# A change to a kernel

A Trainium2 kernel in raw Bass. Each change is traced through the code before it is run; then its result is given, and at the end why.

## The inputs

The reference program's inputs, by name, type and shape:

~~~text
L0_attn_hidden_states: float32 [4, 1024, 256]
L0_attn_w_q: float32 [64, 256]
L0_attn_w_k: float32 [64, 256]
L0_attn_w_v: float32 [64, 256]
L0_attn_w_o: float32 [256, 64]
L0_attn_gate: float32 [1]
L0_attn_memory: float32 [64, 64]
L0_attn_memory_norm: float32 [64]
L0_ffn_gate_w: float32 [2, 256]
L0_ffn_w1: float32 [2, 256, 1024]
L0_ffn_b1: float32 [2, 1024]
L0_ffn_w2: float32 [2, 1024, 256]
L0_ffn_b2: float32 [2, 256]
L0_ffn_sw1: float32 [256, 1024]
L0_ffn_sb1: float32 [1024]
L0_ffn_sw2: float32 [1024, 256]
L0_ffn_sb2: float32 [256]
L0_c: float32 [4, 256]
L0_wmod: float32 [256, 1536]
L1_attn_W_qkv: float32 [256, 768]
L1_attn_b_qkv: float32 [768]
L1_attn_W_out: float32 [256, 256]
L1_attn_b_out: float32 [256]
L1_ffn_router_w: float32 [256, 16]
L1_ffn_router_b: float32 [16]
L1_ffn_w_gate: float32 [16, 256, 352]
L1_ffn_w_up: float32 [16, 256, 352]
L1_ffn_w_down: float32 [16, 352, 256]
L1_ffn_sw_gate: float32 [256, 352]
L1_ffn_sw_up: float32 [256, 352]
L1_ffn_sw_down: float32 [352, 256]
L1_c: float32 [4, 256]
L1_wmod: float32 [256, 1536]
~~~

## The kernel

This version passes the check below. Parts that the changes do not touch are left out, as marked.

~~~python
from contextlib import ExitStack
import concourse.bass as bass
from concourse import mybir
F32 = mybir.dt.float32
F32R = mybir.dt.float32r
BF16 = mybir.dt.bfloat16
U32 = mybir.dt.uint32
ALU = mybir.AluOpType
ACT = mybir.ActivationFunctionType
AX = mybir.AxisListType
P = 128
B, S, D = 4, 1024, 256
# ... lines 13 to 15 left out
NT = B * NC
# ... lines 17 to 21 left out
WIN, STEP = 64, 32
# ... lines 23 to 26 left out
SLOTS = E1 * CAP
# ... lines 28 to 31 left out
NSLOT = SLOTS // P
# ... lines 33 to 95 left out
def mod_columns(pe, o, wm, scb, tiles):
    for i, jt in enumerate(tiles):
# ... lines 98 to 101 left out
def mod_rows(pe, Y, wm, scb, j, m):
    for b in range(B):
        for t_ in range(T2):
            ins = pe.matmul(Y[0:m, b // 2, (b % 2) * D:(b % 2 + 1) * D], scb[:, b, t_:t_ + 1].to_broadcast([P, m]),
# ... lines 106 to 127 left out
        ins = v.bn_stats(ln.st[:, b, :], x[:, b, c, 0:D])
# ... lines 129 to 131 left out
        ins = v.bn_aggr(ln.mv[:, b, :], ln.st[:, b, :])
# ... lines 133 to 149 left out
        ins = v.tensor_scalar(xn[:, b, :], x[:, b, c, 0:D], ln.mv[:, b, 0:1], ln.y[:, b:b + 1], ALU.subtract, ALU.mult)
# ... lines 151 to 159 left out
def modulate(act, dst, X, mod, scale, shift):
    for b in range(B):
        for t in range(T2):
            ins = act.activation(dst[:, t, b * P:(b + 1) * P], X[:, t, b * P:(b + 1) * P], ACT.Identity,
                                 bias=mod[:, shift, t, b:b + 1], scale=mod[:, scale, t, b:b + 1])
# ... lines 165 to 169 left out
def layer0(nc, sb, sem, a, k, X, Y, dram):
    with ExitStack() as s:
# ... lines 172 to 202 left out
        place, down_place = t("place", [P, NT]), t("down_place", [P, NT])
# ... lines 204 to 234 left out
        for e in range(3):
# ... lines 236 to 240 left out
            for g in range(T2):
                hs = slice(g * HT0 // 2, (g + 1) * HT0 // 2)
# ... lines 243 to 254 left out
        G = Steps("mhalf ident0 ident causal0 causalf tri0 tri trib causal zerob onesb ipos place")
# ... lines 256 to 258 left out
        an, av, ap, aa, at = sems("norma_vec", "attn_vec", "norma_pool", "attn_act", "attn_pe")
# ... lines 260 to 270 left out
        FA = Steps([n for i in range(HT0) for n in (f"relu{i}", f"hi{i}")])
# ... lines 272 to 282 left out
        bs = [slice(b * P, (b + 1) * P) for b in range(B)]
        aug = [slice(b * (DM + 1), (b + 1) * (DM + 1)) for b in range(B)]
        dm = [slice(b * DM, (b + 1) * DM) for b in range(B)]
# ... lines 286 to 293 left out
        def _(sp):
# ... lines 295 to 309 left out
            sp.wait_ge(at, AT(NC - 1, "state"))
# ... lines 311 to 329 left out
        def _(pool):
# ... lines 331 to 368 left out
            pool.tensor_copy(place[:], ipos[:]).then_inc(sp_, 1)
# ... lines 370 to 394 left out
        def _(act):
# ... lines 396 to 398 left out
            def xn_a(c):
                act.wait_ge(an, AN(c, "nb"))
                reach(act, at, AT(c - 1, "v"))
                for b in range(B):
                    ins = act.activation(xa[:, b], x[:, b, c, 0:D], ACT.Identity, bias=lna.nb[:, b:b + 1], scale=lna.y[:, b:b + 1])
                ins.then_inc(aa, 1)
            def h_a(c):
                act.wait_ge(at, AT(c, "xT"))
                modulate(act, hT, X, mod, 1, 0).then_inc(aa, 1)
            def sigma_a(c):
                act.wait_ge(at, AT(c, "qk"))
                reach(act, at, AT(c - 1, "state"))
                act.activation(ex[:], X[:, 3], ACT.Relu, scale=-1.0).then_inc(aa, 1)
                act.activation(sg[:], X[:, 3], ACT.Relu).then_inc(aa, 1)
                act.wait_ge(aa, AA(c, "neg"))
                act.activation(ex[:], ex[:], ACT.Exp, scale=-1.0).then_inc(aa, 1)
            def v_a(c):
                act.wait_ge(at, AT(c, "v"))
                act.wait_ge(sv, SV(0, "vones"))
                reach(act, at, AT(c - 1, "state"))
# ... lines 419 to 425 left out
            def xn_b(c):
# ... lines 427 to 429 left out
                for b in range(B):
                    ins = act.activation(hB[:, b], x[:, b, c, 0:D], ACT.Identity, bias=lnb.nb[:, b:b + 1], scale=lnb.y[:, b:b + 1])
# ... lines 432 to 469 left out
            act.activation(gv[:, 0:1], gcol[:], ACT.Exp, scale=-1.0).then_inc(sa, 1)
# ... lines 471 to 530 left out
        def _(v):
# ... lines 532 to 554 left out
            def scores(c):
                v.wait_ge(at, AT(c, "scores"))
                reach(v, at, AT(c - 1, "state"))
                if c == 0:
                    v.wait_ge(sp_, G(0, "causal"))
                v.tensor_tensor(amask, X[:, 3].rearrange("p (b q) -> p b q", b=B), causal.unsqueeze(1).to_broadcast([P, B, P]), ALU.mult).then_inc(av, 1)
                v.wait_ge(at, AT(c, "kT"))
                v.tensor_copy(ktok, X[:, 2, B * DM:2 * B * DM].rearrange("p (b d) -> p b d", b=B)).then_inc(av, 1)
            def combine(c):
                v.wait_ge(at, AT(c, "state"))
# ... lines 565 to 579 left out
                v.tensor_tensor(memn[:], mem[:, :, 0:DM], rd[:, 0, :].unsqueeze(2).to_broadcast([P, B, DM]), ALU.mult).then_inc(av, 1)
                reach(v, bt, BT(c - 1, "combT"))
                v.tensor_tensor(comb[:], loc[:, :, 0:DM], rd[:, 1, :].unsqueeze(2).to_broadcast([P, B, DM]), ALU.mult).then_inc(av, 1)
# ... lines 583 to 631 left out
            def low_b(c):
                for t_ in range(T2):
                    v.wait_ge(ba, BA(c, f"hi{t_}"))
                    v.tensor_tensor(hS[:, 1, t_], X[:, t_], hS[:, 0, t_].bitcast(F32), ALU.subtract).then_inc(bv, 1)
            def slot_b(c):
                j = slice(B * c, B * c + B)
# ... lines 638 to 640 left out
                v.tensor_tensor(slotf[:], place[:, j], X[:, 3, RANK:RANK + B], ALU.subtract).then_inc(sv_slot, 1)
# ... lines 642 to 644 left out
                if c == NC - 1:
# ... lines 646 to 648 left out
                    v.tensor_tensor(zslot[:], place[:, 0:1], n0f[:], ALU.add).then_inc(endv, 1)
                    v.wait_ge(av, AV(c, "comb"))
                    v.memset(zrow, 0.0).then_inc(endv, 1)
            def lo(c, i):
                v.wait_ge(fa, FA(c, f"hi{i}"))
# ... lines 654 to 690 left out
            v.tensor_tensor(wog[:], garow, woT.unsqueeze(1).to_broadcast([DM, B, D]), ALU.mult).then_inc(sv, 1)
            v.wait_ge(sp_, G(0, "place"))
            v.tensor_scalar(down_place[:], place[:], -1.0, float(S0 - 1), ALU.mult, ALU.add).then_inc(sv, 1)
            for c in TURNS:
                for i in range(HT0):
                    if isF(c if i else c - 1):
                        lo(c if i else c - 1, (i - 1) % HT0)
# ... lines 698 to 738 left out
            lo(NC - 1, HT0 - 1)
# ... lines 740 to 780 left out
        def _(pe):
            def turn_a(c):
# ... lines 783 to 789 left out
                ins.then_inc(at, 1)
            def qk_a(c):
# ... lines 792 to 798 left out
                ins.then_inc(at, 1)
            def v_a(c):
# ... lines 801 to 807 left out
                ins.then_inc(at, 1)
            def scores_a(c):
# ... lines 810 to 812 left out
                ins.then_inc(at, 1)
# ... lines 814 to 816 left out
                ins.then_inc(at, 1)
            def values_a(c):
# ... lines 819 to 825 left out
                ins.then_inc(at, 1)
# ... lines 827 to 829 left out
                ins.then_inc(at, 1)
# ... lines 831 to 833 left out
                ins.then_inc(at, 1)
# ... lines 835 to 863 left out
            def up(c, i):
# ... lines 865 to 873 left out
                cols = slice(i * P, (i + 1) * P)
# ... lines 875 to 916 left out
            for c in TURNS:
                for i in range(HT0):
# ... lines 919 to 947 left out
                    if c == NC - 2 and i == 5:
                        pe.wait_ge(low_w, NW)
                        pe.wait_ge(ba, BA(NC - 1, "combT"))
                        for o in range(2):
                            for h in range(HT0):
                                for j in range(2):
                                    ins = pe.matmul(X[:, 2, o * D:(o + 1) * D], rb1[:, o, h:h + 1].to_broadcast([P, P]), rw2[:, o, h, j].bitcast(F32),
# ... lines 955 to 1022 left out
def layer1_attention(nc, sb, sem, a, k, w, X, Y, dram, shared):
    with ExitStack() as s:
# ... lines 1025 to 1059 left out
        WV = Steps("lo hm par0 par1 gahalf gaabs ga wog bog gbhalf gbabs gb")
        WA, WT_ = Steps("hi sb cb"), Steps("ga gb sb cb")
# ... lines 1062 to 1065 left out
        PV, PA = Steps("even scores max sub sum recip prob pair0 pair1 pairsT attT"), Steps("exp diag")
        OV, OA, OT = Steps("zT z x"), Steps("zpairs"), Steps("z out")
        FV = Steps(LN_VEC + "scale h logits top topi kept".split())
# ... lines 1069 to 1085 left out
        def _(sp):
# ... lines 1087 to 1109 left out
            for b in range(B):
                sp.dma_start(dram["tokens"][b * S:(b + 1) * S, D:2 * D].rearrange("(c p) d -> p c d", p=P),
                             k["gbrow"][:, b:b + 1].to_broadcast([P, NC, D])).then_inc(gates_out, 16)
# ... lines 1113 to 1167 left out
        def _(act):
            def norm(c):
                act.wait_ge(nt, NT_(c, "xT"))
                for b in range(B):
                    for t_ in range(T2):
                        ins = act.activation(hT[:, t_, b, bass.ds(c * P, P)], Y[:, t_, b * P:(b + 1) * P], ACT.Identity,
                                             bias=mod[:, 0, t_, b:b + 1], scale=mod[:, 1, t_, b:b + 1])
# ... lines 1175 to 1185 left out
            def pairs(c):
                act.wait_ge(st, ST(c, "scores"))
                reach(act, pv, PV(c - 1, "scores"))
                for q in range(4):
                    part = slice(32 * q, 32 * q + 32)
                    ins = act.copy(raw[part], X[part].rearrange("p b (r n) -> p (b r) n", n=P)[:, :, part])
# ... lines 1192 to 1198 left out
            def exp(c):
                act.wait_ge(pv, PV(c, "sub"))
                act.activation(ex[:], sc[:], ACT.Exp, scale=HD ** -0.5).then_inc(pa, 1)
# ... lines 1202 to 1244 left out
        def _(v):
# ... lines 1246 to 1260 left out
            v.wait_ge(wa, WA(0, "hi"))
            v.tensor_tensor(w["qkvl"][:], qkv[:], w["qkvh"][:].bitcast(F32), ALU.subtract).then_inc(wv, 1)
            v.wait_ge(na, NA(1, "h"))
            def window(c):
                for i, first in ((0, STEP), (1, 0)):
                    v.wait_ge(sa, SA(c, f"win{i}"))
                    cols = slice(i * WIN, (i + 1) * WIN)
                    hi, lo = (win[:, j, :, :, cols].rearrange("p t b n -> p (t b) n") for j in range(2))
                    v.tensor_tensor(lo, hT[:].rearrange("p t b n -> p (t b) n")[:, :, bass.ds(c * WIN + first, WIN)],
                                    hi.bitcast(F32), ALU.subtract).then_inc(sv, 1)
            def projections(c):
                v.wait_ge(st, ST(c, "qk"))
                v.tensor_tensor(qk[:], X[:], w["bqk"][:].unsqueeze(1).to_broadcast([P, B, 2 * D]), ALU.add).then_inc(sv, 1)
            def less_max(c):
# ... lines 1275 to 1281 left out
                v.tensor_tensor(sc[:], sc[:], mx[:].unsqueeze(2).to_broadcast([P, R, HD]), ALU.subtract).then_inc(pv, 1)
            def softmax(c):
                v.wait_ge(pa, PA(c, "exp"))
                v.reduce_sum(sm[:], ex[:], AX.X).then_inc(pv, 1)
                v.wait_ge(pv, PV(c, "sum"))
                v.reciprocal(sm[:], sm[:]).then_inc(pv, 1)
                v.wait_ge(pv, PV(c, "recip"))
                v.tensor_tensor(ex[:], ex[:], sm[:].unsqueeze(2).to_broadcast([P, R, HD]), ALU.mult).then_inc(pv, 1)
# ... lines 1290 to 1311 left out
            def normed(c):
                norm_vector(v, lnf, fv, FV, c, x, xnf, fp, FP(c, "pow"), fv, FV(c - 1, "scale"))
            def modulated(c):
# ... lines 1315 to 1317 left out
                v.wait_ge(fv, FV(c, "scale"))
                v.tensor_tensor(h[:], h[:], w["sb"][:], ALU.add).then_inc(fv, 1)
            def logits(c):
                v.wait_ge(ft, FT_(c, "logits"))
                reach(v, fv, FV(c - 1, "kept"))
                v.tensor_tensor(lg[:], Y[:, 2, 0:B * E1].rearrange("p (b e) -> p b e", b=B),
                                w["rb"][:].unsqueeze(1).to_broadcast([P, B, E1]), ALU.add).then_inc(fv, 1)
# ... lines 1325 to 1348 left out
            for g in range(T2):
                ins = v.tensor_tensor(w["wog"][:, :, g, :], garow[:], wout[:, g:g + 1, :].to_broadcast([P, B, D]), ALU.mult)
            ins.then_inc(wv, 1)
            v.tensor_tensor(w["bog"][:], garow[:], bout[:].unsqueeze(1).to_broadcast([P, B, D]), ALU.mult).then_inc(wv, 1)
# ... lines 1353 to 1386 left out
        def _(pe):
            bs = [slice(b * P, (b + 1) * P) for b in range(B)]
# ... lines 1389 to 1410 left out
            def scores(c):
                pe.wait_ge(sv, SV(c, "qk"))
                for b in range(B):
                    for wi in range(2):
                        part = slice(WIN * (1 - wi), WIN * (2 - wi))
                        for g in range(T2):
                            r = 2 * (b % 2) + g
                            ins = pe.matmul(X[:, 2 * wi + b // 2, r * P:(r + 1) * P], qk[part, b, g * P:(g + 1) * P],
                                            qk[part, b, D + g * P:D + (g + 1) * P], start=True, stop=True)
                ins.then_inc(st, 1)
            def values(c):
                pe.wait_ge(sa, SA(c, "pairs"))
                for g in range(T2):
                    for t_ in range(T2):
                        cols = slice(2 * D + g * P, 2 * D + (g + 1) * P)
# ... lines 1426 to 1490 left out
class Unit:
    def __init__(self, u):
        self.u, self.pair, self.q, self.r = u, u // 2, u % 2, u % NBUF
    def next(self):
        return Unit(self.u + 1)
    def last(self):
        return Unit(self.u - 1)
class Swiglu:
    PRE_A, PRE_V, PRE_T = ["hin0", "hin1"], ["hin0", "hin1"], ["turn0", "turn1"]
    MAIN_A = [f"{n}{f}" for f in range(3) for n in ("silu", "hi")]
    MAIN_V = [f"{n}{f}" for f in range(3) for n in ("mul", "lo")]
# ... lines 1502 to 1516 left out
    def run(self, turn, first, end):
        first(Unit(0))
        for u in range(self.units):
            turn(Unit(u), u + 1 < self.units, u > 0)
        end(Unit(self.units - 1))
# ... lines 1522 to 1530 left out
    def gate_up(self, pe, un, f, wg, wu):
# ... lines 1532 to 1534 left out
        for base, wt, name in ((0, wg, "gate"), (2, wu, "up")):
# ... lines 1536 to 1544 left out
            for hf, (n0, n) in enumerate(self.halves):
# ... lines 1546 to 1549 left out
    def down(self, pe, un, wd):
        pe.wait_ge(self.main_v, self.MV(un.u, "lo2"))
        for j in range(self.tiles):
# ... lines 1553 to 1556 left out
            for f, (_, m) in enumerate(FT):
                rows = slice(j * P, (j + 1) * P)
# ... lines 1559 to 1570 left out
        return ap.rearrange("p (h n) -> p h n", h=len(self.halves))
    def silu(self, act, un, f, between=lambda: None):
        m = FT[f][1]
        act.wait_ge(self.main_t, self.MT(un.u, f"gate{f}"))
        reach(act, self.main_v, self.MV(un.u - 1, f"mul{f}"))
        act.activation(self.split(self.sil[0:m, f, :]), self.psum(0, m), ACT.Silu).then_inc(self.main_a, 1)
        between()
        act.wait_ge(self.main_v, self.MV(un.u, f"mul{f}"))
        reach(act, self.down_t, self.DN(un.u - 2, f"tile{self.tiles - 1}"))
        act.copy(self.acth[0:m, un.q, f, :], self.act[0:m, f, :]).then_inc(self.main_a, 1)
    def take_down(self, act, un, scale=None, free=None):
        for j in range(self.tiles):
            act.wait_ge(self.down_t, self.DN(un.u, f"tile{j}"))
            if j == 0 and free is not None:
                reach(act, *free)
            if scale is None:
                ins = act.copy(self.out[:, un.q, j, :], self.Y[:, 2 + j % 2, 0:D])
            else:
                ins = act.mul(self.out[:, un.q, j, :], self.Y[:, 2 + j % 2, 0:D], scale[:, j:j + 1])
            ins.then_inc(self.down_a, 1)
    def hin_lo(self, v, un, t):
        v.wait_ge(self.pre_a, self.PA(un.u, f"hin{t}"))
        n = self.tiles * P
        v.tensor_tensor(self.hin[:, un.q, 1, t, :], self.Y[:, 0:2].rearrange("p a n -> p (a n)")[:, 0:n],
                        self.hin[:, un.q, 0, t, :].bitcast(F32), ALU.subtract).then_inc(self.pre_v, 1)
    def mul(self, v, un, f, between=lambda: None):
        m = FT[f][1]
        v.wait_ge(self.main_t, self.MT(un.u, f"up{f}"))
        v.wait_ge(self.main_a, self.MA(un.u, f"silu{f}"))
        v.tensor_tensor(self.split(self.act[0:m, f, :]), self.psum(2, m), self.split(self.sil[0:m, f, :]), ALU.mult).then_inc(self.main_v, 1)
        between()
        v.wait_ge(self.main_a, self.MA(un.u, f"hi{f}"))
        v.tensor_tensor(self.actl[0:m, un.q, f, :], self.act[0:m, f, :], self.acth[0:m, un.q, f, :].bitcast(F32),
                        ALU.subtract).then_inc(self.main_v, 1)
def expert_inputs(sb, sem, s, k):
    near = sb("ew_rows", [P, 2, CAP // P, HROW], F32, s)
    far = k["x"][:].rearrange("p b c d -> p (b c d)")[:, 0:2 * (CAP // P) * HROW].rearrange("p (r j w) -> p r j w", r=2, w=HROW)
    return {
        "raw": sb("ew_raw", [P, 2, 2, T2, F1], F32, s), "rawd": sb("ew_rawd", [P, 2, 3, D], F32, s),
        "rows": [near[:, 0], near[:, 1], far[:, 0], far[:, 1]],
        "from": sb("ew_from", [P, NSLOT], U32, s), "to": sb("ew_to", [P, NSLOT], U32, s),
        "sums": sb("shared_sums", [P, 2, 4, D], F32, s), "stored": [sem(f"sw_stored{q}", s) for q in range(2)],
        "weights_in": [sem(f"ew_weights{q}", s) for q in range(2)], "rows_in": [sem(f"ew_rows{r}", s) for r in range(NBUF)],
    }
def load_expert_weights(sp, a, pre, un):
    q = un.q
    wd = a["L1_ffn_w_down"][un.u]
    for dst, src in (
        (pre["raw"][:, q, 0], a["L1_ffn_w_gate"][un.u].rearrange("(t p) n -> p t n", p=P)),
        (pre["raw"][:, q, 1], a["L1_ffn_w_up"][un.u].rearrange("(t p) n -> p t n", p=P)),
        (pre["rawd"][:, q, 0:2], wd[0:2 * P].rearrange("(t p) n -> p t n", p=P)),
        (pre["rawd"][0:F1 - 2 * P, q, 2], wd[2 * P:F1]),
    ):
        sp.dma_start(dst, src).then_inc(pre["weights_in"][q], 16)
def gather_expert_rows(pool, dram, pre, un):
    for j in range(CAP // P):
        n = un.u * (CAP // P) + j
        pool.indirect_dma_start(pre["rows"][un.r][:, j, :], None, dram["tokens"], bass.IndirectOffsetOnAxis(pre["from"][:, n:n + 1], 0),
                                bounds_check=B * S - 1, oob_is_err=False).then_inc(pre["rows_in"][un.r], 16)
def shared_and_routing(nc, sb, sem, a, k, X, Y, dram, shared, pre):
    with ExitStack() as s:
        t = lambda n, shape, dt=F32: sb(n, shape, dt, s)
        x = k["x"]
        sw = Swiglu(nc, sb, sem, s, "shared", X, Y, k["ident"], 4, [(0, 4 * P)], 2 * B, pre["sums"])
        raw, rawd, loads = shared["raw"], shared["rawd"], shared["loads"]
        wg = (t("sw_gh", [P, T2, F1], F32R), t("sw_gl", [P, T2, F1], F32R))
        wu = (t("sw_uh", [P, T2, F1], F32R), t("sw_ul", [P, T2, F1], F32R))
        wd = (t("sw_dh", [P, 3, D], F32R), t("sw_dl", [P, 3, D], F32R))
        rows = t("sw_rows", [P, 2, 4, D])
        NK = 2
        tri, onesb = t("tri", [P, P], BF16), t("onesb", [P, P], BF16)
        trif = t("trif", [P, P])
        ie, ief, lane = t("ie", [P, P], U32), t("ief", [P, E1]), t("lane", [P, P], BF16)
        pn, pnf, tn, tnf = t("pn", [P, 1], U32), t("pnf", [P, 1]), t("tn", [P, NT], U32), t("tnf", [P, NT])
        ti = t("ti", [P, NK, NT])
        one_hot, prod = t("one_hot", [P, NK, NT, E1]), t("prod", [P, NK, NT, E1])
        lg, ex = prod[:, 0], t("ex", [P, NT, E1])
        cnt = t("cnt", [P, NT * E1], BF16)
        keep, tot, incl = t("keep", [P, E1, NT]), t("tot", [P, E1, NT]), t("incl", [P, E1, NT])
        before = t("before", [P, NT, E1])
# ... lines 1651 to 1659 stand in the diff
        BS = Steps("gated whole")
        MX, tail = Steps("gated whole"), sem("sw_mixed_last", s)
        wts_a, wts_v, rt_v, rt_a, rt_t, rt_p = (sem(n, s) for n in ("sw_split_act", "sw_split_vec", "slots_vec", "slots_act", "slots_pe", "slots_pool"))
# ... lines 1663 to 1669 stand in the diff
        block = s.enter_context(nc.Block())
        half = lambda un: x[:, un.pair, 4 * un.q:4 * un.q + 4, :]
        lgt = k["logits"][:].rearrange("p b c e -> p (b c) e")
        top = k["top"][:].rearrange("p b c e -> p (b c) e")
        topi = k["topi"][:].rearrange("p b c e -> p (b c) e")
        @block.sync
        def _(sp):
            def load(un):
                reach(sp, base, BS(un.u - 2, "whole"))
                sp.dma_start(rows[:, un.q], dram["tokens"][un.u * 4 * P:(un.u + 1) * 4 * P, 0:D].rearrange("(j p) d -> p j d", p=P)).then_inc(rows_in[un.q], 16)
            def first(un):
                load(un)
                load(un.next())
                for q in range(2):
                    load_expert_weights(sp, a, pre, Unit(q))
            def turn(un, after, before_):
                if un.u + 2 < 2 * B:
                    load(Unit(un.u + 2))
                if before_:
                    store(un.last())
            def store_last(un):
                sp.wait_ge(tail, 2 * 4)
                send(un)
            def store(un):
                sp.wait_ge(mixed, MX(un.u, "whole"))
                send(un)
            def send(un):
                sp.dma_start(dram["out"][un.u * 4 * P:(un.u + 1) * 4 * P].rearrange("(j p) d -> p j d", p=P), sw.out[:, un.q]).then_inc(stored[un.q], 16)
            sw.eng = sp
            sw.run(turn, first, store_last)
        @block.gpsimd
        def _(pool):
            pool.memset(trif[:], 1.0).then_inc(rt_p, 1)
            pool.wait_ge(rt_p, RP(0, "tri0"))
            pool.affine_select(out=trif[:], in_=trif[:], compare_op=ALU.is_ge, fill=0.0, base=-1,
                               pattern=[[1, P]], channel_multiplier=-1).then_inc(rt_p, 1)
            pool.iota(ie[:], pattern=[[1, P]], base=0, channel_multiplier=0).then_inc(rt_p, 1)
            pool.iota(pn[:], pattern=[[0, 1]], base=1, channel_multiplier=1).then_inc(rt_p, 1)
            pool.iota(tn[:], pattern=[[P, NT]], base=0, channel_multiplier=0).then_inc(rt_p, 1)
            def keep_base(un):
                pool.wait_ge(sw.pre_t, sw.PT(un.u, "turn1"))
                pool.tensor_tensor(rows[:, un.q], rows[:, un.q], k["gbrow"][:, un.pair:un.pair + 1, :].to_broadcast([P, 4, D]), ALU.mult).then_inc(base, 1)
                pool.wait_ge(base, BS(un.u, "gated"))
                pool.tensor_tensor(half(un), half(un), rows[:, un.q], ALU.add).then_inc(base, 1)
            for u in range(6):
                keep_base(Unit(u))
            pool.wait_ge(rt_v, RV(0, "from"))
            pool.wait_ge(picks_out, 16)
            gather_expert_rows(pool, dram, pre, Unit(0))
            keep_base(Unit(6))
            gather_expert_rows(pool, dram, pre, Unit(1))
            keep_base(Unit(7))
        @block.scalar
        def _(act):
            act.wait_ge(loads, 16 * 4)
            for i, (dst, src) in enumerate(((wg[0][:], raw[:, 0]), (wu[0][:], raw[:, 1]), (wd[0][:, 0:2], rawd[:, 0:2]),
                                            (wd[0][0:F1 - 2 * P, 2], rawd[0:F1 - 2 * P, 2]))):
                act.copy(dst, src).then_inc(wts_a, 1)
            def first(un):
                for t_ in range(T2):
                    sw.hin_hi(act, un, t_)
                act.wait_ge(rt_v, RV(0, "gap"))
                act.activation(ex[:], lg[:], ACT.Exp).then_inc(rt_a, 1)
                act.activation(e2[:], e2[:], ACT.Exp).then_inc(rt_a, 1)
                act.wait_ge(rt_p, RP(0, "tri"))
                act.copy(tri[:], trif[:]).then_inc(rt_a, 1)
                act.activation(onesb[:], trif[:], ACT.Identity, bias=1.0, scale=0.0).then_inc(rt_a, 1)
            def turn(un, after, before_):
                sw.silu(act, un, 0)
                if after:
                    sw.hin_hi(act, un.next(), 0)
                if before_:
                    down(un.last())
                if un.u == 2:
                    act.wait_ge(rt_v, RV(0, "v0"))
                    act.dma_start(dram["tokens"][:, 2 * D:HROW].rearrange("(t p) w -> p t w", p=P), picks[:]).then_inc(picks_out, 16)
                sw.silu(act, un, 1)
                if after:
                    sw.hin_hi(act, un.next(), 1)
                sw.silu(act, un, 2)
            def down(un):
                sw.take_down(act, un, free=(stored[un.q], 16 * un.pair))
            sw.eng = act
            sw.run(turn, first, down)
        def did(ins):
            ins.then_inc(rt_v, 1)
        def route_pairs(v):
            bc = lambda ap: ap.unsqueeze(2).to_broadcast([P, NT, E1])
            v.wait_ge(rt_p, RP(0, "tn"))
            did(v.tensor_copy(lane[:], ie[:]))
            did(v.tensor_copy(pnf[:], pn[:]))
            did(v.tensor_copy(tnf[:], tn[:]))
            did(v.tensor_tensor(lg[:], lgt, top[:, :, 0:1].to_broadcast([P, NT, E1]), ALU.subtract))
            did(v.tensor_tensor(e2[:], top[:, :, 1], top[:, :, 0], ALU.subtract))
            did(v.tensor_copy(ti[:], topi[:, :, 0:NK].rearrange("p t k -> p k t")))
            v.tensor_copy(ief[:], ie[:, 0:E1])
            did(v.tensor_copy(picks[:, :, 2:4], topi[:, :, 0:NK]))
            v.wait_ge(rt_v, RV(0, "picked"))
            v.drain()
            for kk in range(NK):
                did(v.tensor_tensor(one_hot[:, kk], ief[:].unsqueeze(1).to_broadcast([P, NT, E1]), bc(ti[:, kk]), ALU.is_equal))
            v.wait_ge(rt_v, RV(0, "oh1"))
            did(v.tensor_tensor(cnt[:].rearrange("p (t e) -> p t e", e=E1), one_hot[:, 0], one_hot[:, 1], ALU.add))
            did(v.memset(keep[:], 1.0))
            v.wait_ge(rt_v, RV(0, "keep1"))
            did(v.memset(keep[:, :, 0:1], 0.0))
        def route_tiles_before(v):
            v.wait_ge(rt_t, RT(0, "count"))
            did(v.tensor_copy(tot[:], Y[:, 3, 0:NT * E1].rearrange("p (t e) -> p e t", e=E1)))
            v.wait_ge(rt_v, RV(0, "tot"))
            flat = lambda ap: ap.rearrange("p e t -> p (e t)")
            did(v.tensor_tensor_scan(flat(incl[:]), flat(keep[:]), flat(tot[:]), 0.0, ALU.mult, ALU.add))
            v.wait_ge(rt_v, RV(0, "scan"))
            did(v.tensor_tensor(incl[:], incl[:], tot[:], ALU.subtract))
            v.wait_ge(rt_v, RV(0, "excl"))
            did(v.tensor_tensor(before[:], Y[:, 2, 0:NT * E1].rearrange("p (t e) -> p t e", e=E1), incl[:].rearrange("p e t -> p t e"), ALU.add))
            v.wait_ge(rt_v, RV(0, "before"))
        def route_places(v):
            for kk in range(NK):
                if kk == 0:
                    v.wait_ge(rt_a, RA(0, "exp"))
                ins = v.tensor_tensor(prod[:, kk], one_hot[:, kk], before[:], ALU.mult)
            did(ins)
            v.wait_ge(rt_v, RV(0, "prod"))
            did(v.reduce_sum(pos[:].rearrange("p k t -> p (k t)"), prod[:].rearrange("p k t e -> p (k t) e"), AX.X))
            v.wait_ge(rt_v, RV(0, "pos"))
            did(v.tensor_scalar(tile[:], pos[:], float(P), None, ALU.is_ge))
            for n in range(2, CAP // P):
                v.wait_ge(rt_v, RV(0, f"t{n - 1}"))
                did(v.scalar_tensor_tensor(out=tile[:], in0=pos[:], scalar=float(n * P), in1=tile[:], op0=ALU.is_ge, op1=ALU.add))
            v.wait_ge(rt_v, RV(0, "t4"))
            did(v.scalar_tensor_tensor(out=lof[:], in0=tile[:], scalar=-float(P), in1=pos[:], op0=ALU.mult, op1=ALU.add))
            did(v.scalar_tensor_tensor(out=hif[:], in0=ti[:], scalar=float(CAP // P), in1=tile[:], op0=ALU.mult, op1=ALU.add))
            did(v.tensor_scalar(over[:], pos[:], float(CAP), float(4 * SLOTS), ALU.is_ge, ALU.mult))
            v.wait_ge(rt_v, RV(0, "over"))
            did(v.tensor_tensor(hif[:], hif[:], over[:], ALU.add))
        def route_weights(v):
            v.wait_ge(rt_a, RA(0, "e2"))
            did(v.reduce_sum(z[:], ex[:], AX.X))
            v.wait_ge(rt_v, RV(0, "z"))
            did(v.reciprocal(z[:], z[:]))
            v.wait_ge(rt_v, RV(0, "rz"))
            did(v.tensor_tensor(e2[:], e2[:], z[:], ALU.mult))
            v.wait_ge(rt_v, RV(0, "p2"))
            did(v.scalar_tensor_tensor(out=val[:], in0=z[:], scalar=1e-9, in1=e2[:], op0=ALU.add, op1=ALU.add))
            v.wait_ge(rt_v, RV(0, "sum"))
            did(v.reciprocal(val[:], val[:]))
            v.wait_ge(rt_v, RV(0, "rs"))
# ... lines 1818 to 1835 stand in the diff
            v.wait_ge(rt_v, RV(0, "ids0"))
            did(v.tensor_tensor(ids[:], X[:, 1, NSLOT:2 * NSLOT], ids[:], ALU.add))
            v.wait_ge(rt_v, RV(0, "ids"))
            did(v.tensor_scalar(pre["from"][:], ids[:], -1.0, 0.0, ALU.add, ALU.max))
            did(v.tensor_scalar(empty[:], ids[:], 0.0, float(4 * SLOTS), ALU.is_equal, ALU.mult))
            v.wait_ge(rt_v, RV(0, "empty"))
            did(v.scalar_tensor_tensor(out=pre["to"][:], in0=ids[:], scalar=-1.0, in1=empty[:], op0=ALU.add, op1=ALU.add))
        @block.vector
        def _(v):
            for i, (lo, src, hi) in enumerate(((wg[1][:], raw[:, 0], wg[0][:]), (wu[1][:], raw[:, 1], wu[0][:]),
                                               (wd[1][:, 0:2], rawd[:, 0:2], wd[0][:, 0:2]),
                                               (wd[1][0:F1 - 2 * P, 2], rawd[0:F1 - 2 * P, 2], wd[0][0:F1 - 2 * P, 2]))):
                v.wait_ge(wts_a, i + 1)
                v.tensor_tensor(lo, src, hi.bitcast(F32), ALU.subtract).then_inc(wts_v, 1)
            def first(un):
                for t_ in range(T2):
                    sw.hin_lo(v, un, t_)
                route_pairs(v)
            def turn(un, after, before_):
                at = un.u
                sw.mul(v, un, 0)
                if after:
                    sw.hin_lo(v, un.next(), 0)
                if at == 0:
# ... lines 1860 to 1878 stand in the diff
                v.wait_ge(sw.down_a, sw.DN(un.u, "tile3"))
                v.tensor_tensor(o, o, k["gbrow"][:, un.pair:un.pair + 1, :].to_broadcast([P, 4, D]), ALU.mult).then_inc(mixed, 1)
                v.wait_ge(base, BS(un.u, "whole"))
                v.wait_ge(mixed, MX(un.u, "gated"))
                v.tensor_tensor(o, o, half(un), ALU.add).then_inc(mixed, 1)
            def mix_tiles(un):
                v.wait_ge(base, BS(un.u, "whole"))
                for j in range(4):
                    o = sw.out[:, un.q, j]
                    v.wait_ge(sw.down_a, sw.DN(un.u, f"tile{j}"))
                    v.tensor_tensor(o, o, k["gbrow"][:, un.pair, :], ALU.mult).then_inc(tail, 1)
                    v.wait_ge(tail, 2 * j + 1)
                    v.tensor_tensor(o, o, half(un)[:, j], ALU.add).then_inc(tail, 1)
            sw.eng = v
            sw.run(turn, first, mix_tiles)
        @block.tensor
        def _(pe):
            def counts():
                pe.wait_ge(rt_v, RV(0, "cnt"))
                pe.wait_ge(rt_a, RA(0, "ones"))
                pe.matmul(Y[:, 2], tri[:], cnt[:], start=True, stop=True)
                pe.matmul(Y[:, 3], onesb[:], cnt[:], start=True, stop=True).then_inc(rt_t, 1)
            def place(g):
                pe.wait_ge(rt_v, RV(0, f"grp{g}"))
                for i in range(GRP):
                    ins = pe.matmul(X[:, 1, 0:2 * NSLOT], at_lane[:, g % 2, i], at_tile[:, g % 2, i].rearrange("p a n -> p (a n)"),
                                    start=g == 0 and i == 0, stop=g == NGRP - 1 and i == GRP - 1)
                ins.then_inc(rt_t, 1)
            def turn_in(un, t_):
                pe.wait_ge(rows_in[un.q], 16 * (un.pair + 1))
                sw.turn_in(pe, un, t_, rows[:, un.q])
            def first(un):
                for t_ in range(T2):
                    turn_in(un, t_)
                pe.wait_ge(wts_v, 4)
            def turn(un, after, before_):
                sw.gate_up(pe, un, 0, wg, wu)
                if after:
                    turn_in(un.next(), 0)
                if before_:
# ... lines 1919 to 1933 stand in the diff
def experts(nc, sb, sem, a, k, X, Y, dram, pre):
    with ExitStack() as s:
        t = lambda n, shape, dt=F32: sb(n, shape, dt, s)
        NTE = CAP // P
        sw = Swiglu(nc, sb, sem, s, "expert", X, Y, k["ident"], NTE, [(0, CAP // 2), (CAP // 2, CAP // 2)], E1)
        raw, rawd, rows, weights_in, rows_in = (pre[n] for n in ("raw", "rawd", "rows", "weights_in", "rows_in"))
        wgu = [t(f"ew_{n}", [P, 2, 2, T2, F1], F32R) for n in ("h", "l")]
        wdn = [t(f"ew_d{n}", [P, 2, 3, D], F32R) for n in ("h", "l")]
        chosen, wt = t("ew_chosen", [P, NTE, 2]), t("ew_weight", [P, 2, NTE])
        added = [sem(f"ew_added{q}", s) for q in range(2)]
        high, split = sem("ew_high", s), sem("ew_split", s)
        weighed, gated = (sem(f"ew_{n}", s) for n in ("weighed", "gated"))
        HI, SPL, WE = Steps("gu d01 d2"), Steps("gul d01l d2l"), Steps("chosen weight")
        arrived = lambda un: 16 * NTE * (un.u // NBUF + 1)
        M2 = F1 - 2 * P
        block = s.enter_context(nc.Block())
        @block.sync
        def _(sp):
            def load(un):
                if un.u < 2:
                    return
                reach(sp, split, SPL(un.u - 2, "d2l"))
                load_expert_weights(sp, a, pre, un)
            def turn(un, after, before):
                if after:
                    load(un.next())
            sw.eng = sp
            sw.run(turn, load, lambda un: None)
        @block.gpsimd
        def _(pool):
            def add(un, tilewise=False):
                reach(pool, added[1 - un.q], 16 * NTE * (un.pair + un.q))
                if not tilewise:
                    pool.wait_ge(gated, un.u + 1)
                for j in range(NTE):
                    if tilewise:
                        pool.wait_ge(gated, un.u + 1 + j)
                    n = un.u * NTE + j
                    pool.indirect_dma_start(dram["out"], bass.IndirectOffsetOnAxis(pre["to"][:, n:n + 1], 0), sw.out[:, un.q, j, :], None,
                                            compute_op=ALU.add,
                                            bounds_check=B * S - 1, oob_is_err=False).then_inc(added[un.q], 16)
            def gather(un):
                reach(pool, gated, un.u - NBUF + 1)
                gather_expert_rows(pool, dram, pre, un)
            def first(un):
                for q in range(2):
                    pool.wait_ge(pre["stored"][q], 16 * B)
            def turn(un, after, before):
                if un.u + 2 < E1:
                    gather(Unit(un.u + 2))
                if before:
                    add(un.last())
            sw.eng = pool
            sw.run(turn, first, lambda un: add(un, True))
            for q in range(2):
                pool.wait_ge(added[q], 16 * NTE * E1 // 2)
        @block.scalar
        def _(act):
            def split(un):
                act.wait_ge(weights_in[un.q], 64 * (un.pair + 1))
                reach(act, sw.main_t, sw.MT(un.u - 2, "up2"))
                act.copy(wgu[0][:, un.q], raw[:, un.q]).then_inc(high, 1)
            def split_out(un):
                reach(act, sw.down_t, sw.DN(un.u - 2, f"tile{NTE - 1}"))
                act.copy(wdn[0][:, un.q, 0:2], rawd[:, un.q, 0:2]).then_inc(high, 1)
                act.copy(wdn[0][0:M2, un.q, 2], rawd[0:M2, un.q, 2]).then_inc(high, 1)
            def first(un):
                sw.hin_hi(act, un, 0)
                split(un)
                sw.hin_hi(act, un, 1)
                split_out(un)
            def turn(un, after, before):
                sw.silu(act, un, 0)
                if after:
                    sw.hin_hi(act, un.next(), 0)
                if before:
                    down(un.last())
                if after:
                    split(un.next())
                sw.silu(act, un, 1)
# ... lines 2014 to 2023 left out
        def _(v):
            def weights(un):
                v.wait_ge(rows_in[un.r], arrived(un))
                reach(v, weighed, WE(un.u - 1, "weight"))
                v.scalar_tensor_tensor(out=chosen[:], in0=rows[un.r][:, :, 2 * D + 2:HROW], scalar=float(un.u), in1=rows[un.r][:, :, 2 * D:2 * D + 2],
                                       op0=ALU.is_equal, op1=ALU.mult).then_inc(weighed, 1)
# ... lines 2030 to 2102 left out
def kernel(**inputs):
    import numpy as np
    import concourse.bacc as bacc
    from concourse.bass_utils import run_bass_kernel_spmd
# ... lines 2107 to 2116 left out
~~~

## The check

Each version is built for the chip and then run in the instruction-level simulator with its race detector on. The run must end, and the outputs must be finite and agree with the reference within bounds. A version can fail by a data race, a semaphore race, a deadlock, NaN or inf, wrong values, a read of memory that it has not written, or a refusal by the build. The simulator fills memory that was never written with NaN and refuses most reads of bytes that still belong to an earlier tile. The race detector takes semaphore waits and drains, with what follows from them, as order. Queue order serves between TensorE's matmuls and transposes, except in the row-tile case below; on another engine it does not order a compute instruction's write after an earlier compute instruction's read, whatever the distance. It also counts as data races, when nothing orders them, two engines on one PSUM bank and 32-partition quadrant, reads included; two matmuls from different row tiles of one tiling mode into one bank and quadrant; and two Pool instructions in which different Q7 cores both read or both write the same 16 partitions, the cores being counted from each operand's start partition. A wait on an engine's compute instruction covers its earlier compute instructions. Most reads of SBUF or PSUM bytes last written under another tensor's name are refused, padding included.

## Change 1, to the kernel above

~~~diff
--- before.py
+++ after.py
@@ -1651,9 +1651,11 @@
         z, e2, val, pos = t("z", [P, NT]), t("e2", [P, NT]), t("val", [P, NT]), t("pos", [P, NK, NT])
         tile, over, lof, hif = (t(n, [P, NK, NT]) for n in ("tile", "over", "lof", "hif"))
         picks = t("picks", [P, NT, 4])
+        marks = [[], [0], [1], [2, 3], [4], [5, 6], [7], []]
         GRP, NGRP = 8, NK * NT // 8
         at_lane = t("at_lane", [P, 2, GRP, P], BF16)
         at_tile = t("at_tile", [P, 2, GRP, 2, NSLOT], BF16)
+        hit = tot[:].rearrange("p e t -> p (e t)").bitcast(BF16)[:, 0:GRP * NSLOT].rearrange("p (i n) -> p i n", i=GRP)
         ids, empty = t("ids", [P, NSLOT]), t("empty", [P, NSLOT])
         rows_in = [sem(f"sw_rows{q}", s) for q in range(2)]
         mixed, base = sem("sw_mixed", s), sem("sw_base", s)
@@ -1663,7 +1665,7 @@
         picks_out = sem("picks_stored", s)
         stored = pre["stored"]
         RV = Steps("lane pn tn sub gap ti picked oh0 oh1 cnt keep1 keep0 tot scan excl before prod pos t1 t2 t3 t4 lof hi0 over hi "
-                   "z rz p2 sum rs v1 v0 " + " ".join(f"grp{g}" for g in range(8)) + " ids0 ids from empty to")
+                   "z rz p2 sum rs v1 v0 " + " ".join(f"hit{g} lanes{g} part{g} grp{g}" for g in range(8)) + " ids0 ids from empty to")
         RA = Steps("exp e2 tri ones")
         RT = Steps("count " + " ".join(f"grp{g}" for g in range(8)))
         RP = Steps("tri0 tri ie pn tn")
@@ -1818,18 +1820,21 @@
             did(v.tensor_tensor(picks[:, :, 1], val[:], e2[:], ALU.mult))
             did(v.tensor_tensor(picks[:, :, 0], val[:], z[:], ALU.mult))
         def group(g):
-            return [(g // 4, (g % 4) * GRP + i) for i in range(GRP)]
+            return g // 4, slice((g % 4) * GRP, (g % 4 + 1) * GRP)
         def mark(v, g):
-            q = g % 2
-            v.wait_ge(rt_v, RV(0, "hi"))
+            kk, tts = group(g)
+            rows_of = lambda ap, n: ap[:, kk, tts].unsqueeze(2).to_broadcast([P, GRP, n])
+            lanes = lambda n: lane[:, 0:n].unsqueeze(1).to_broadcast([P, GRP, n])
+            v.wait_ge(rt_v, RV(0, "hi") if g == 0 else RV(0, f"grp{g - 1}"))
+            did(v.tensor_tensor(hit, lanes(NSLOT), rows_of(hif, NSLOT), ALU.is_equal))
             if g >= 2:
                 v.wait_ge(rt_t, RT(0, f"grp{g - 2}"))
-            for i, (kk, tt) in enumerate(group(g)):
-                lo, hi = lof[:, kk, tt:tt + 1], hif[:, kk, tt:tt + 1]
-                v.tensor_scalar(at_lane[:, q, i], lane[:], lo, None, ALU.is_equal)
-                v.tensor_scalar(at_tile[:, q, i, 0], lane[:, 0:NSLOT], hi, pnf[:, 0:1], ALU.is_equal, ALU.mult)
-                ins = v.tensor_scalar(at_tile[:, q, i, 1], lane[:, 0:NSLOT], hi, tnf[:, tt:tt + 1], ALU.is_equal, ALU.mult)
-            did(ins)
+            did(v.tensor_tensor(at_lane[:, g % 2], lanes(P), rows_of(lof, P), ALU.is_equal))
+        def scale(v, g):
+            kk, tts = group(g)
+            v.wait_ge(rt_v, RV(0, f"hit{g}"))
+            did(v.tensor_tensor(at_tile[:, g % 2, :, 1], hit, tnf[:, tts].unsqueeze(2).to_broadcast([P, GRP, NSLOT]), ALU.mult))
+            did(v.tensor_scalar(at_tile[:, g % 2, :, 0], hit, pnf[:, 0:1], None, ALU.mult))
         def slot_tokens(v):
             v.wait_ge(rt_t, RT(0, f"grp{NGRP - 1}"))
             did(v.tensor_copy(ids[:], X[:, 1, 0:NSLOT]))
@@ -1860,19 +1865,21 @@
                     route_tiles_before(v)
                 if at == 1:
                     route_weights(v)
-                if 1 <= at <= 4:
-                    mark(v, 2 * at - 2)
-                if at == 5:
-                    slot_tokens(v)
+                for g in marks[at]:
+                    mark(v, g)
+                    if g != marks[at][-1]:
+                        scale(v, g)
                 if before_:
                     mix(un.last())
+                if at == 2 * B - 1:
+                    slot_tokens(v)
                 sw.mul(v, un, 1)
                 if at == 0:
                     route_places(v)
-                if 1 <= at <= 4:
-                    mark(v, 2 * at - 1)
                 if after:
                     sw.hin_lo(v, un.next(), 1)
+                if marks[at]:
+                    scale(v, marks[at][-1])
                 sw.mul(v, un, 2)
             def mix(un):
                 o = sw.out[:, un.q]
@@ -1919,15 +1926,13 @@
                     if un.u == 1:
                         pe.wait_ge(rt_v, RV(0, "before"))
                     sw.down(pe, un.last(), wd)
-                    if 2 <= un.u <= 5:
-                        place(2 * un.u - 3)
+                    for g in marks[un.u - 1][-1:] + marks[un.u][:-1]:
+                        place(g)
                 else:
                     counts()
                 sw.gate_up(pe, un, 1, wg, wu)
                 if after:
                     turn_in(un.next(), 1)
-                if 1 <= un.u <= 4:
-                    place(2 * un.u - 2)
                 sw.gate_up(pe, un, 2, wg, wu)
             sw.eng = pe
             sw.run(turn, first, lambda un: sw.down(pe, un, wd))
~~~

### Trace

1. Hunks in order.
   - Hunk 1 adds the list `marks` (one entry for each of eight turns) and `hit`, a BF16 view of `tot` of shape [P, GRP, NSLOT].
   - Hunk 2 gives RV four steps per group (`hit lanes part grp`) instead of one.
   - Hunk 3 rewrites `group` and `mark` and adds `scale`. Touched: `hit`, `at_lane`, `at_tile`, `lane`, `lof`, `hif`, `pnf`, `tnf`, `rt_v`, `rt_t`.
   - Hunk 4 reorders the vector `turn`: marks follow the list, the last `scale` moves behind `hin_lo(…, 1)`, and `slot_tokens` moves from turn 5 (before `mix`) to turn 7 (after `mix`).
   - Hunk 5 reschedules `place(g)` on the TensorE queue (X bank 1, `rt_t`).

2. Size and ownership of `hit`. The steps t1 to t4 and `range(2, CAP // P)` give CAP // P = 5, so NSLOT = 5·E1. NT is 32, from B = 4 and S/P = 8 tiles per batch; this agrees with eight groups, 2·32/8. `tot` holds E1·32 fp32 values per partition, which is 64·E1 BF16 elements. `hit` needs 8·5·E1 = 40·E1, so it fits. `hit` is a view of `tot`, so the bytes keep that name. The last printed reader of `tot` is the `excl` subtraction on VectorE. `mark(v, 0)` waits for RV `hi`, a later step of the same engine, which covers that read. No hazard here.

3. Operands and values.
   - `lanes(NSLOT)` and `rows_of(hif, NSLOT)` are both [P, 8, NSLOT]; group g uses kk = g // 4 and columns (g % 4)·8 onward, the same pairs as the old list.
   - `lane` is BF16 0..127 and exact. `hit` is 0 or 1.
   - Products with `pnf` (1..128) and `tnf` (128·t, at most 3968) are exact in BF16.
   - Index 0 still carries `pnf` and index 1 `tnf`. The two writes swap order, but `grp{g}` comes after both.
   - The inputs are SBUF operands starting at partition 0, so the different-quadrant hang described in the Trainium skill's VectorE page does not apply.

4. RV counting. Do increments match names? Each group executes hit, lanes (in `mark`), then part, grp (in `scale`). Turn 1: `route_weights` finishes through `v0`, then mark 0, and later scale 0. Turn 3, `marks[3] = [2, 3]`: mark 2, scale 2, mark 3, then scale 3 after `hin_lo`. Turn 5 does likewise for 5 and 6, turn 6 does 7. The sequence is hit0 lanes0 part0 grp0 … grp7, then `ids0`, matching the Steps string. All increments come from VectorE through `did`.

5. Races over the two-slot buffers. `mark(g)` waits `grp{g-1}` before it overwrites `hit`, covering both reads by scale(g−1). `scale` waits `hit{g}` before reading it. `at_lane[:, g % 2]` is written after `rt_t` `grp{g-2}`, and `at_tile` follows on the same queue behind that wait. `place(g)` waits `grp{g}`, which covers `lanes{g}` and `part{g}`. These accesses are ordered.

6. Does `place` visit every group, in order? `marks[u-1][-1:] + marks[u][:-1]` gives: u=1 none; u=2 [0]; u=3 [1, 2]; u=4 [3]; u=5 [4, 5]; u=6 [6]; u=7 [7]. The start flag falls on group 0 and the stop flag on group 7.

7. Could the marks and places wait on each other? Middle trip, turn 3: VectorE does mul 0, hin_lo, mark 2 (needs `rt_t` grp0, placed in turn 2), scale 2, then mark 3, which needs `rt_t` grp1. TensorE in turn 3 reaches place(1) after `sw.down` of unit 2 and needs only grp1, made at the end of VectorE's turn 2; place(2) then needs grp2, made before mark 3. ACT's `down(2)` needs the store of unit 0, released by mix(0) in turn 1. No cycle there. Turn 5 has the same form with groups 4, 5 and 6: mark 6 needs `rt_t` grp4, and place(4) precedes place(5).

8. `slot_tokens` in its new place. In turn 7 VectorE now runs

   `if before_: mix(un.last())`
   `if at == 2 * B - 1: slot_tokens(v)`

   `un.last()` is Unit(6). Which waits stand inside mix(6)? It waits `sw.down_a` for tile3 of unit 6, then after one multiply `v.wait_ge(base, BS(un.u, "whole"))`. `BS` has two steps per unit, so unit 6 `whole` means base = 14.

9. Who raises `base` to 14? Only Pool's `keep_base`, two per unit. The Pool program is untouched by the diff:

   `for u in range(6): keep_base(Unit(u))`
   `pool.wait_ge(rt_v, RV(0, "from"))`
   `pool.wait_ge(picks_out, 16)`
   `gather_expert_rows(pool, dram, pre, Unit(0))`
   `keep_base(Unit(6))`

   The loop gives units 0 to 5, base = 12. Pool then stops until RV `from`.

10. Who makes `from`? The one producer is in `slot_tokens`: `did(v.tensor_scalar(pre["from"][:], ids[:], -1.0, 0.0, ALU.add, ALU.max))`. In the new order it stands behind mix(6) on VectorE's queue. VectorE in mix(6) waits for base ≥ 14; Pool, at 12, waits for `from`; VectorE cannot issue `from` until mix(6) finishes. That is a closed cycle between two in-order programs.

11. Could another path break it? Nothing else printed increments `base`, and no other engine increments `rt_v`. Before the change `slot_tokens` ran in turn 5 ahead of mix(4), which needed only base = 10, so Pool passed its wait with time to spare. Would mix(5) in turn 6 stop earlier? It needs base = 12, which the loop supplies once unit 5's `turn1` is done, so execution does reach turn 7. Then mul 0, hin_lo (skipped, `after` is false) and the first multiply of mix(6) complete, and the wait on 14 never ends.

12. Weight of the findings. The view, the values, the RV count, the buffers and the place order hold up. The cycle of steps 8 to 10 does not depend on timing: Pool's `from` wait precedes `keep_base(6)`, VectorE's mix(6) precedes `slot_tokens`. No race or build refusal was found that would come before it. The forecast is a deadlock in turn 7 of the shared stage.

Verdict before the run: it deadlocks (chance of passing: 2 in 100).

### Result

The version deadlocked.

~~~text
DeadlockException: Deadlock detected!
simulate(): machine quiescent with 17 timeline(s) still parked — deadlock:
  Core 0: DVE waits for PL, PL waits for DVE.
  The program has branches, so an instruction said to be still to come may never run.
  Core 0: DVE is stuck at I-11624 (EventSemaphore, just before kernel.py:1890): sw_base (Sem208) is 12 and must be >= 14. PL I-11040 (TensorTensor, kernel.py:1713) would add 1, but comes 11 instructions after I-11023, where PL is stuck; 3 more instructions would add to it.
  Core 0: PL is stuck at I-11023 (EventSemaphore, just before kernel.py:1628): slots_vec (Sem212) is 65 and must be >= 68. DVE I-11627 (TensorCopy, kernel.py:1840) would add 1, but comes 2 instructions after I-11624, where DVE is stuck; 4 more instructions would add to it.
  Core 0: SP is stuck at I-10987 (DMACopy, kernel.py:1699): sw_mixed (Sem207) is 13 and must
~~~

## Trying a fix

Steps 8 to 10 found this cycle. DVE's sw_base wait, 12 against 14, is mix(6) needing unit 6 `whole`; PL's slots_vec wait, 65 against 68, is `from`, three steps after `grp7`. Moving `keep_base(Unit(6))` ahead of Pool's wait keeps the new `slot_tokens` place.

~~~diff
--- before.py
+++ after.py
@@ -1714,10 +1714,9 @@
                 pool.wait_ge(base, BS(un.u, "gated"))
                 pool.tensor_tensor(half(un), half(un), rows[:, un.q], ALU.add).then_inc(base, 1)
-            for u in range(6):
+            for u in range(7):
                 keep_base(Unit(u))
             pool.wait_ge(rt_v, RV(0, "from"))
             pool.wait_ge(picks_out, 16)
             gather_expert_rows(pool, dram, pre, Unit(0))
-            keep_base(Unit(6))
             gather_expert_rows(pool, dram, pre, Unit(1))
             keep_base(Unit(7))
~~~

Pool now raises `base` to 14 without `from`, since unit 6 needs only its own `turn1`. Then mix(6) ends, `slot_tokens` makes `from`, and Pool gathers units 0 and 1 before `keep_base(Unit(7))`, which only `mix_tiles` needs. All sixteen `base` increments keep their order, and no storage is added. The gathers fill rows apart from `half(un)`. The remaining risk is a race or wrong value that the deadlock hid in turn 7. Chance of passing: 90 in 100.

The patched version passed the check.

The run confirms that with `keep_base(Unit(6))` ahead of Pool's wait the stage ends and no hidden race or wrong value shows; the patched version was not run on a chip. The patch cures the cycle and keeps the whole change. Putting `slot_tokens(v)` back ahead of `mix` in turn 7 is another place to mend, not run.

## Why change 1 failed

Two in-order programs must not each place the instruction that the other waits for behind their own wait; this follows from the program order of the VectorE and Pool queues. The same Pool lines stood in the starting kernel, where `slot_tokens` ran in turn 5 ahead of mix(4), which needs `base` at only 10.

A chip would hang too (not run): the Trainium skill's page on debugging hangs names unsatisfiable semaphore waits as a usual cause of kernel hangs.

The trace in hindsight. The forecast was right, and steps 8 to 10 decided it. Step 11's account of how far execution gets and step 4's sequence of increments agree with the message.

The pass of the patched version supports steps 2 to 7, since it keeps the `hit` view, the marks, the RV names and the place order. The simulator's pass leaves the chip open on those points.

To carry over. When a block that raises a semaphore is moved later on one engine's queue, list the waits it now stands behind, and check whether the increments for those waits sit, on another engine, behind a wait for that same block, directly or through the waits of further engines.
